# A change to a kernel

A Trainium2 kernel in raw Bass. Each change is traced through the code before it is run; then its result is given, and at the end why.

## The inputs

From the reference program:

~~~python
kernel_name = 'mk_perceiver_d1_seqx_r4_3c84a5'
~~~

The reference program's inputs, by name, type and shape:

~~~text
x: float32 [1, 128, 256]
ctx_1024: float32 [1, 12544, 256]
L0_xattn_Wq: float32 [256, 256]
L0_xattn_bq: float32 [256]
L0_xattn_Wk: float32 [256, 256]
L0_xattn_bk: float32 [256]
L0_xattn_Wv: float32 [256, 256]
L0_xattn_bv: float32 [256]
L0_xattn_Wo: float32 [256, 256]
L0_xattn_bo: float32 [256]
L0_attn_wg_w: float32 [256, 256]
L0_attn_wg_b: float32 [256]
L0_attn_wq_w: float32 [256, 256]
L0_attn_wq_b: float32 [256]
L0_attn_wk_w: float32 [256, 256]
L0_attn_wk_b: float32 [256]
L0_attn_wv_w: float32 [256, 256]
L0_attn_wv_b: float32 [256]
L0_attn_out_w: float32 [256, 256]
L0_attn_out_b: float32 [256]
L0_ffn_attn_norm_w: float32 [256]
L0_ffn_ffn_norm_w: float32 [256]
L0_ffn_wq: float32 [256, 256]
L0_ffn_wk: float32 [256, 256]
L0_ffn_wv: float32 [256, 256]
L0_ffn_wo: float32 [256, 256]
L0_ffn_router_w: float32 [256, 8]
L0_ffn_w1: float32 [8, 256, 512]
L0_ffn_w3: float32 [8, 256, 512]
L0_ffn_w2: float32 [8, 512, 256]
L0_ffn_freqs_cis: float32 [512, 16]
~~~

## The kernel

This version passes the check below. Parts that the changes do not touch are left out, as marked.

~~~python
from contextlib import ExitStack
import concourse.bass as bass
from concourse import mybir
F32 = mybir.dt.float32
F32R = mybir.dt.float32r
I32 = mybir.dt.int32
ALU = mybir.AluOpType
ACT = mybir.ActivationFunctionType
AX_X = mybir.AxisListType.X
P = 128
D = 256
DC = D // P
H = 16
HD = D // H
VW = HD + 1
PAIRS = H // 2
KEYS = 12544
BLOCKS = 7
CHUNKS = KEYS // P // BLOCKS
STEPS = CHUNKS // 2
HALF = CHUNKS // 2
GROUPS = 4
GH = H // GROUPS
EXPERTS = 8
INNER = 512
IC = INNER // P
SCALE = 0.25
MASKED = -4.0e9
EPS_LN, EPS_RMS, EPS_Z = 1e-5, 1e-6, 1e-6
WEIGHTS = ["xq", "xk", "xv", "xo", "aq", "ak", "av", "ag", "ao", "fq", "fk", "fv", "fo"]
BIASES = ["bxq", "bxk", "bxv", "bxo", "baq", "bak", "bav", "bag", "bao", "anw", "fnw"]
C_ID, C_BM, C_CA, C_HM, C_MM, C_LT = 0, 128, 256, 384, 392, 408
C_N = C_LT + EXPERTS * EXPERTS
COUNTING = [
    "ch_ready",
    "cl_ready",
    "kv_done",
    "kvf_ready",
    "kh_ready",
    "kl_ready",
    "val_ready",
    "kt_done",
    "kt_ready",
    "mx_done",
    "mx_read",
    "curmax_ready",
    "mparts_ready",
    "mt_done",
    "qmat_ready",
    "bmax_ready",
    "sc_done",
    "exp_ready",
    "pv_done",
    "part_ready",
]
ONCE = [
    "pool_setup", "dve_ident", "dve_pvzero", "act_wkvh", "dve_wkvl",
    "dve_xn", "pe_xnT", "dve_xnT", "pe_q", "dve_qparts", "pe_qT", "dve_qmat", "act_qmat",
    "dve_dmax", "act_bw", "pe_partT", "dve_partT_read",
    "dve_att", "pe_attT", "dve_attT", "pe_xo",
    "dve_a_xn", "pe_a_xnT", "dve_a_xnT", "pe_a_proj", "dve_a_neg", "act_a_exp", "dve_a_qkv",
    "pe_a_qT", "pe_a_kv", "dve_a_kvr", "pe_a_num", "dve_a_out", "pe_a_outT", "dve_a_outT", "pe_a_o",
# ... lines 63 to 69 left out
LOADS = ["ld_x", "ld_const", "ld_q", "ld_kv", "ld_ctx0", "ld_ctx1", "ld_small", "ld_experts0",
         "ld_experts1", "ld_experts2", "ld_experts3", "experts_loaded", "stored"]
def perceiver_layer(nc, dr, out):
    ctx = ExitStack()
    with ctx:
        def sb(name, shape, dt=F32):
            return ctx.enter_context(nc.sbuf_tensor(name, shape, dt))
        S = {n: ctx.enter_context(nc.semaphore(n)) for n in COUNTING + ONCE + LOADS + ["dve_chain"]}
        x = sb("x_in", [P, D])
        w = {n: sb("w_" + n, [P, DC, D]) for n in WEIGHTS}
        router = sb("router", [P, DC, EXPERTS])
        bias = sb("bias", [P, len(BIASES), D])
        const = sb("const", [P, C_N])
        freqs = sb("freqs", [P, HD])
        ident_r = sb("ident_r", [P, P], F32R)
        ones = sb("ones", [P, 1])
        parts = sb("parts", [P, BLOCKS, GROUPS * P])
        bmax = sb("bmax", [P, BLOCKS, H])
        small = sb("small", [P, 512])
        xn = sb("xn", [P, D])
        xnT = sb("xnT", [P, DC, P])
        ARENA = 142 * 1024
        at = [(nc.sbuf_base + 31) // 32 * 32]
        arena_end = at[0] + ARENA
        sb("arena", [P, ARENA // 4])
        arena_start = at[0]
        def place(name, shape, dt=F32):
            size = 4
            for n in shape[1:]:
                size *= n
            h = nc.alloc_sbuf_tensor_at(name, shape, dt, offset=at[0])
            at[0] += (size + 31) // 32 * 32
            assert at[0] <= arena_end, (name, at[0] - arena_end)
            return h
        kT = place("kT", [P, STEPS, PAIRS, 2 * P], F32R)
        ctxT = place("ctxT", [P, CHUNKS, DC, P])
        kparts = [place(f"kparts{i}", [P, PAIRS, P], F32R) for i in range(2)]
# ... lines 107 to 110 left out
        kbias = place("kbias", [P, 2, D])
        probs = [place(f"probs{i}", [P, GH, P]) for i in range(GROUPS)]
        qmat = place("qmat", [P, H, P], F32R)
        qparts = place("qparts", [P, H, 96], F32R)
        stepmax = place("stepmax", [P, STEPS, H])
        curmax = place("curmax", [P, H])
        maxparts = place("maxparts", [P, P], F32R)
        at[0] = arena_start
        w3 = place("w3", [P, EXPERTS, DC, INNER])
# ... lines 120 to 126 left out
        kbd = place("kbd", [P, DC, H // DC, P])
        oT = place("oT", [P, GROUPS, P])
        vaug = place("vaug", [P, H, VW])
        kvr = place("kvr", [P, DC, P + H // DC])
# ... lines 131 to 133 left out
        B = [ctx.enter_context(nc.psum_tensor(f"bank{i}", [P, 512], F32)) for i in range(8)]
        kv_bank, kt_bank, mx_bank, sc_bank, pv_bank = B[0], B[1], B[2:4], B[4:7], B[7]
        ident = const[:, C_ID:C_ID + P]
        def kv_of(j):
            return sc_bank[2] if j % CHUNKS == 1 else kv_bank
        def bv(first, n=1):
            i = BIASES.index(first)
            return bias[:, i:i + n, :]
        def per_head(v, n):
            return v.unsqueeze(2).broadcast_to([v.shape[0], v.shape[1], n])
        def over_heads(v, n):
            return v.unsqueeze(1).broadcast_to([v.shape[0], n, v.shape[1]])
        block = ctx.enter_context(nc.Block())
        @block.sync
        def _(sp):
            def ctx_load(b, half):
                if not isinstance(b, int) or b > 0:
                    sp.wait_ge(S["cl_ready"], b * CHUNKS - CHUNKS + HALF * (half + 1))
                sp.dma_start(ctxT[:, HALF * half:HALF * (half + 1), :, :],
                             dr["ctxT"][b, half]).then_inc(S[f"ld_ctx{half}"], 16)
            def weight(name):
                return w[name][:, :, :], dr["w_" + name].rearrange("(c p) n -> p c n", p=P)
            sp.dma_start(x[:, :], dr["x"]).then_inc(S["ld_x"], 16)
            sp.dma_start(const[:, :], dr["const"]).then_inc(S["ld_const"], 16)
            sp.dma_start(*weight("xq")).then_inc(S["ld_q"], 16)
            for n, name in enumerate(BIASES):
                sp.dma_start(bias[:, n, :], dr[name].partition_broadcast(P)).then_inc(S["ld_q"], 16)
            sp.dma_start(*weight("xk")).then_inc(S["ld_kv"], 16)
            sp.dma_start(*weight("xv")).then_inc(S["ld_kv"], 16)
            ctx_load(0, 0)
            ctx_load(0, 1)
            for name in WEIGHTS[3:]:
                sp.dma_start(*weight(name)).then_inc(S["ld_small"], 16)
            sp.dma_start(router[:, :, :], dr["router"].rearrange("(c p) n -> p c n", p=P)).then_inc(S["ld_small"], 16)
            sp.dma_start(freqs[:, :], dr["freqs"][0:P, :]).then_inc(S["ld_small"], 16)
            with sp.Fori(1, BLOCKS, 1) as b:
                ctx_load(b, 0)
                ctx_load(b, 1)
            sp.wait_ge(S["pv_done"], BLOCKS * CHUNKS * GROUPS)
            sp.wait_ge(S["part_ready"], BLOCKS)
            for e in range(0, EXPERTS, 2):
                for big, name in ((w1, "w1"), (w3, "w3")):
                    for c in range(DC):
                        sp.dma_start(big[:, e:e + 2, c, :],
                                     dr[name][e:e + 2, c * P:(c + 1) * P, :].rearrange("e p n -> p e n")
                                     ).then_inc(S[f"ld_experts{e // 2}"], 16)
                for i in range(2):
                    sp.dma_start(w2[:, e + i, :, :], dr["w2"][e + i].rearrange("(c p) n -> p c n", p=P)
                                 ).then_inc(S[f"ld_experts{e // 2}"], 16)
            for m in range(EXPERTS // 2):
                sp.wait_ge(S[f"ld_experts{m}"], 16 * (2 * DC + 2))
                sp.sem_inc(S["experts_loaded"], 1)
            sp.wait_ge(S["dve_fin"], 1)
            sp.dma_start(out, fin[:, :]).then_inc(S["stored"], 16)
            sp.wait_ge(S["stored"], 16)
        @block.gpsimd
        def _(pool):
            pool.memset(ones[:, :], 1.0)
            pool.memset(val[:, :, :, HD:VW], 1.0)
            pool.memset(qparts[:, :, :].bitcast(F32), 0.0)
            pool.memset(maxparts[:, :].bitcast(F32), 0.0)
            for i in range(2):
                last = pool.memset(kparts[i][:, :, 96:P].bitcast(F32), 1.0)
            last.then_inc(S["pool_setup"], 1)
            pool.wait_ge(S["ld_q"], 16 * (1 + len(BIASES)))
            def context_low(b, j):
                n = b * CHUNKS + j
                pool.wait_ge(S["ch_ready"], n + 1)
                pool.tensor_tensor(cparts[j % 2][:, 1, :, :], ctxT[:, j % CHUNKS, :, :],
                                   cparts[j % 2][:, 0, :, :].bitcast(F32), ALU.subtract
                                   ).then_inc(S["cl_ready"], 1)
            def low_parts(n, i):
                pool.wait_ge(S["kh_ready"], n + 1)
                pool.tensor_tensor(
                    kparts[i][:, :, 32:64],
                    kvf[i][:, 0, :].rearrange("p (a c) -> p a c", c=32),
                    kparts[i][:, :, 0:32].bitcast(F32), ALU.subtract).then_inc(S["kl_ready"], 1)
            def values(b, j):
                if not isinstance(b, int) or b > 0:
                    pool.wait_ge(S["pv_done"], b * (CHUNKS * GROUPS) - (CHUNKS - j - 1) * GROUPS)
                pool.tensor_tensor(
                    val[:, j, :, 0:HD],
                    kvf[j % 2][:, 1, :].rearrange("p (h d) -> p h d", d=HD),
                    bv("bxv")[:, 0, :].rearrange("p (h d) -> p h d", d=HD), ALU.add).then_inc(S["val_ready"], 1)
            def steps(b, last):
                for s in range(STEPS):
                    if s > 0:
                        values(b, 2 * s - 1)
                    low_parts(b * CHUNKS + 2 * s + 1, 1)
                    if not (last and s == STEPS - 1):
                        context_low(b, 2 * s + 3)
                    values(b, 2 * s)
                    if not (last and s == STEPS - 1):
                        low_parts(b * CHUNKS + 2 * s + 2, 0)
                    if not (last and s >= STEPS - 2):
                        context_low(b, 2 * s + 4)
                values(b, CHUNKS - 1)
# ... lines 231 to 233 left out
            context_low(0, 2)
            steps(0, False)
            with pool.Fori(1, BLOCKS - 1, 1) as b:
                steps(b, False)
            steps(BLOCKS - 1, True)
        @block.scalar
        def _(act):
            def context_high(b, j):
                n = b * CHUNKS + j
                act.wait_ge(S[f"ld_ctx{j % CHUNKS // HALF}"], (b + j // CHUNKS) * 16 + 16)
                if not isinstance(b, int) or n >= 2:
                    act.wait_ge(S["kv_done"], n - 1)
                act.activation(cparts[j % 2][:, 0, :, :], ctxT[:, j % CHUNKS, :, :], ACT.Copy
                               ).then_inc(S["ch_ready"], 1)
            act.wait_ge(S["ld_kv"], 32)
            for i, name in enumerate(("xk", "xv")):
                last = act.activation(wkv[:, 0, :, i * D:(i + 1) * D], w[name][:, :, :], ACT.Copy)
            last.then_inc(S["act_wkvh"], 1)
            context_high(0, 0)
            context_high(0, 1)
            act.wait_ge(S["pe_qT"], GROUPS)
            for g in (1, 3):
                act.activation(qmat[0:96, GH * g:GH * (g + 1), :],
                               B[2 + g][0:96, :].rearrange("p (h q) -> p h q", q=P), ACT.Copy
                               ).then_inc(S["act_qmat"], 1)
            def high_parts(n, i):
                act.wait_ge(S["kvf_ready"], n + 1)
                if not isinstance(n, int) or n >= 2:
                    act.wait_ge(S["kt_done"], 2 * n - 2)
                for seg in (0, 2):
                    last = act.activation(kparts[i][:, :, 32 * seg:32 * seg + 32],
                                          kvf[i][:, 0, :].rearrange("p (a c) -> p a c", c=32), ACT.Copy)
                last.then_inc(S["kh_ready"], 1)
            def exponentials(c, k):
                for k in (k, k + 1):
                    n = c * (CHUNKS * GROUPS) + k
                    act.wait_ge(S["sc_done"], n + 1)
                    if k >= GROUPS:
                        act.wait_ge(S["pv_done"], n - (GROUPS - 1))
                    act.activation(probs[k % GROUPS][:, :, :],
                                   sc_bank[k % 3][:, :].rearrange("p (h q) -> p h q", q=P), ACT.Exp
                                   ).then_inc(S["exp_ready"], 1)
            def steps(b, first, last):
                for s in range(STEPS):
                    if not first:
                        exponentials(b - 1, 8 * s)
                        exponentials(b - 1, 8 * s + 2)
                    high_parts(b * CHUNKS + 2 * s + 1, 1)
                    if not (last and s == STEPS - 1):
                        context_high(b, 2 * s + 3)
                    if not first:
                        exponentials(b - 1, 8 * s + 4)
                        exponentials(b - 1, 8 * s + 6)
                    if not (last and s == STEPS - 1):
                        high_parts(b * CHUNKS + 2 * s + 2, 0)
                    if not (last and s >= STEPS - 2):
                        context_high(b, 2 * s + 4)
            act.wait_ge(S["pool_setup"], 1)
            high_parts(0, 0)
            context_high(0, 2)
            steps(0, True, False)
            with act.Fori(1, BLOCKS - 1, 1) as b:
                steps(b, False, False)
            steps(BLOCKS - 1, False, True)
            for k in range(0, CHUNKS * GROUPS, 2):
                exponentials(BLOCKS - 1, k)
            act.wait_ge(S["dve_dmax"], 1)
            act.activation(bmax[:, :, :], bmax[:, :, :], ACT.Exp).then_inc(S["act_bw"], 1)
            act.wait_ge(S["dve_a_neg"], 1)
            act.activation(tc[:, :], tc[:, :], ACT.Exp)
            act.activation(tb[:, D:2 * D], tb[:, D:2 * D], ACT.Exp, scale=-1.0).then_inc(S["act_a_exp"], 1)
            for g in range(GROUPS):
                act.wait_ge(S["dve_c_sub"], g + 1)
                act.activation(sm[:, GH * g:GH * (g + 1), :], sm[:, GH * g:GH * (g + 1), :], ACT.Exp,
                               scale=SCALE).then_inc(S["act_c_exp"], 1)
            for g in (1, 3):
                act.wait_ge(S["pe_c_pT"], g + 1)
                act.activation(pT[:, GH * g:GH * (g + 1), :],
                               B[g][:, :].rearrange("p (h q) -> p h q", q=P), ACT.Copy).then_inc(S["act_c_pT"], 1)
            act.wait_ge(S["dve_m_sub"], 1)
            act.activation(small[:, 8:16], small[:, 8:16], ACT.Exp).then_inc(S["act_m_exp"], 1)
            def expert(e, i):
                act.wait_ge(S["pe_m_h"], e + 1)
                if not isinstance(e, int) or e >= 2:
                    act.wait_ge(S["dve_m_g"], e - 1)
                act.activation(sig[i], B[i][:, :], ACT.Sigmoid).then_inc(S["act_m_sig"], 1)
                act.wait_ge(S["pe_m_gT"], e + 1)
                if not isinstance(e, int) or e >= 2:
                    act.wait_ge(S["pe_m_down"], e - 1)
                act.activation(gT[i], B[4 + i][:, :], ACT.Copy).then_inc(S["act_m_gT"], 1)
            sig = [sm[:, 4 * i:4 * i + 4, :].rearrange("p a b -> p (a b)") for i in range(2)]
            gT = [pT[:, 4 * i:4 * i + 4, :].rearrange("p a b -> p (a b)") for i in range(2)]
# ... lines 326 to 331 left out
        def _(pe):
            def transpose_d(src, bank, done):
                for c in range(DC):
                    last = pe.transpose(bank[:, c * P:(c + 1) * P], src[:, c * P:(c + 1) * P], ident)
                last.then_inc(S[done], 1)
            def project(srcT, names, bank):
                for i, name in enumerate(names):
                    for c in range(DC):
                        last = pe.matmul(bank[:, i * D:(i + 1) * D], srcT[:, c, :], w[name][:, c, :],
                                         start=(c == 0), stop=(c == DC - 1))
                return last
# ... lines 343 to 346 left out
            pe.wait_ge(S["ld_q"], 16 * (1 + len(BIASES)))
            project(xnT, ["xq"], B[1]).then_inc(S["pe_q"], 1)
            pe.wait_ge(S["dve_qparts"], 1)
            pe.wait_ge(S["dve_ident"], 1)
            pe.wait_ge(S["pool_setup"], 1)
            for g in range(GROUPS):
                for h in range(GH):
                    last = pe.transpose(B[2 + g][0:96, h * P:(h + 1) * P].bitcast(F32R), qparts[:, GH * g + h, :],
                                        ident_r[:, :])
                last.then_inc(S["pe_qT"], 1)
            def keys_values(b, j, some=None):
                n = b * CHUNKS + j
                products = [(a, v, c) for a, v in ((0, 0), (1, 0), (0, 1)) for c in range(DC)]
                if some != 1:
                    pe.wait_ge(S["cl_ready"], n + 1)
                    if j % CHUNKS == 2:
                        pe.wait_ge(S["kvf_ready"], n - 1)
                    elif j != 1 and j != CHUNKS + 1 and j > 0:
                        pe.wait_ge(S["kvf_ready"], n)
                bank = kv_of(j)
                for i, (a, v, c) in enumerate(products):
                    if some is None or i // (len(products) // 2) == some:
                        last = pe.matmul(bank[:, :], cparts[j % 2][:, a, c, :], wkv[:, v, c, :],
                                         start=(i == 0), stop=(i == len(products) - 1))
                if some != 0:
                    last.then_inc(S["kv_done"], 1)
            def turn_keys(b, j, u):
                n = b * CHUNKS + j
                if u == 0:
                    pe.wait_ge(S["kl_ready"], n + 1)
                if u == 1 or not isinstance(b, int) or n > 0:
                    pe.wait_ge(S["kt_ready"], 2 * n + u)
                for p in range(PAIRS // 2):
                    last = pe.transpose(kt_bank[:, p * P:(p + 1) * P].bitcast(F32R),
                                        kparts[j % 2][:, u * (PAIRS // 2) + p, :], ident_r[:, :])
                last.then_inc(S["kt_done"], 1)
            def max_scores(b, s, v):
                m = b * (8 * STEPS) + (8 * s + v)
                pe.wait_ge(S["kt_ready"], b * (2 * CHUNKS) + 4 * s + (3 if v < 4 else 4))
                if not isinstance(b, int) or m >= 2:
                    pe.wait_ge(S["mx_read"], m - 1)
                for a in range(2):
                    last = pe.matmul(mx_bank[v % 2][:, a * 2 * P:(a + 1) * 2 * P], qmat[0:96, 2 * v + a, :],
                                     kT[0:96, s, v, :], start=True, stop=True)
                last.then_inc(S["mx_done"], 1)
            def turn_max(b):
                pe.wait_ge(S["mparts_ready"], b * 2 + 2)
                pe.transpose(mx_bank[0][:, 0:P].bitcast(F32R), maxparts[:, :], ident_r[:, :]).then_inc(S["mt_done"], 1)
            def scores(c, k):
                for k in (k, k + 1):
                    n, g = c * (CHUNKS * GROUPS) + k, k % GROUPS
                    if k < GROUPS:
                        pe.wait_ge(S["qmat_ready"], c * GROUPS + (g + 1))
                    if k >= 3:
                        pe.wait_ge(S["exp_ready"], n - 2)
                    j = k // GROUPS
                    for i in range(2):
                        p = 2 * g + i
                        last = pe.matmul(sc_bank[k % 3][:, i * 2 * P:(i + 1) * 2 * P],
                                         kT[:, j // 2, p, (j % 2) * P:(j % 2 + 1) * P],
                                         qmat[:, 2 * p:2 * p + 2, :], start=True, stop=True)
                    last.then_inc(S["sc_done"], 1)
            def weighted_values(c, k):
                for k in (k, k + 1):
                    j, g = k // GROUPS, k % GROUPS
                    pe.wait_ge(S["exp_ready"], c * (CHUNKS * GROUPS) + k + 1)
                    if g == 0:
                        pe.wait_ge(S["val_ready"], c * CHUNKS + (j + 1))
                    for r in range(GH):
                        last = pe.matmul(pv_bank[32 * r:32 * r + VW, g * P:(g + 1) * P], val[:, j, GH * g + r, :],
                                         probs[g][:, r, :], start=(k == 0), stop=(j == CHUNKS - 1),
                                         skip_group_check=True)
                    last.then_inc(S["pv_done"], 1)
            def quarter(b, s, i, first, last):
                k = 8 * s + 2 * i
                if not first:
                    scores(b - 1, k)
                    if k > 0:
                        weighted_values(b - 1, k - 2)
                turn_keys(b, 2 * s + i // 2, i % 2)
                ms, v = (s, 2 * i - 4) if i >= 2 else (s - 1, 2 * i + 4)
                if ms >= 0 and i != 2:
                    max_scores(b, ms, v)
                if i == 0 and s > 0:
                    keys_values(b, 2 * s + 1)
                if i == 2 and s > 0 and not (last and s == STEPS - 1):
                    keys_values(b, 2 * s + 2)
                if ms >= 0 and i == 2:
                    max_scores(b, ms, v)
                if ms >= 0:
                    max_scores(b, ms, v + 1)
            def steps(b, first, last):
                for s in range(STEPS):
                    for i in range(4):
                        quarter(b, s, i, first, last)
                if not last:
                    keys_values(b, CHUNKS + 1, 0)
                max_scores(b, STEPS - 1, 4)
                if not last:
                    keys_values(b, CHUNKS + 1, 1)
                max_scores(b, STEPS - 1, 5)
                if not first:
                    weighted_values(b - 1, 8 * STEPS - 2)
                max_scores(b, STEPS - 1, 6)
                max_scores(b, STEPS - 1, 7)
                if not last:
                    keys_values(b, CHUNKS + 2)
                turn_max(b)
            pe.wait_ge(S["dve_wkvl"], 2)
            pe.wait_ge(S["dve_pvzero"], 1)
            pe.wait_ge(S["dve_qmat"], 2)
            pe.wait_ge(S["act_qmat"], 2)
            for j in range(3):
                keys_values(0, j)
            steps(0, True, False)
            with pe.Fori(1, BLOCKS - 1, 1) as b:
                steps(b, False, False)
            steps(BLOCKS - 1, False, True)
            for k in range(0, 8 * STEPS, 2):
                scores(BLOCKS - 1, k)
                if k > 0:
                    weighted_values(BLOCKS - 1, k - 2)
            weighted_values(BLOCKS - 1, 8 * STEPS - 2)
            pe.wait_ge(S["part_ready"], BLOCKS)
            for b in range(BLOCKS):
                if b >= 2:
                    pe.wait_ge(S["dve_partT_read"], b - 1)
                for g in range(GROUPS):
                    last = pe.transpose(B[5 + b % 2][:, g * P:(g + 1) * P], parts[:, b, g * P:(g + 1) * P], ident)
                last.then_inc(S["pe_partT"], 1)
            pe.wait_ge(S["dve_att"], 1)
            transpose_d(xn, B[0], "pe_attT")
            pe.wait_ge(S["dve_attT"], 1)
            pe.wait_ge(S["ld_small"], 16 * (len(WEIGHTS) - 3 + 2))
            project(xnT, ["xo"], B[1]).then_inc(S["pe_xo"], 1)
            pe.wait_ge(S["dve_a_xn"], 1)
            transpose_d(xn, B[0], "pe_a_xnT")
            pe.wait_ge(S["dve_a_xnT"], 1)
            project(xnT, ["aq", "ak"], B[1]).then_inc(S["pe_a_proj"], 1)
            project(xnT, ["av", "ag"], B[2]).then_inc(S["pe_a_proj"], 1)
            pe.wait_ge(S["dve_a_qkv"], 1)
            transpose_d(ta, B[3], "pe_a_qT")
            for c in range(DC):
                pe.matmul(B[4][:, c * D:c * D + P], ta[:, D + c * P:D + (c + 1) * P], tb[:, c * P:(c + 1) * P],
                          start=True, stop=True)
                last = pe.matmul(B[4][:, c * D + P:c * D + P + 1], ta[:, D + c * P:D + (c + 1) * P], ones[:, :],
                                 start=True, stop=True)
            last.then_inc(S["pe_a_kv"], 1)
            pe.wait_ge(S["dve_a_kvr"], 1)
            for c in range(DC):
                last = pe.matmul(B[5][:, c * D:c * D + P + H // DC], xnT[:, c, :], kvr[:, c, :], start=True, stop=True)
            last.then_inc(S["pe_a_num"], 1)
            pe.wait_ge(S["dve_a_out"], 1)
            transpose_d(xn, B[0], "pe_a_outT")
            pe.wait_ge(S["dve_a_outT"], 1)
            project(xnT, ["ao"], B[1]).then_inc(S["pe_a_o"], 1)
            pe.wait_ge(S["dve_c_xn"], 1)
            transpose_d(xn, B[0], "pe_c_xnT")
            pe.wait_ge(S["dve_c_xnT"], 1)
            project(xnT, ["fq", "fk"], B[1]).then_inc(S["pe_c_proj"], 1)
            project(xnT, ["fv"], B[2]).then_inc(S["pe_c_proj"], 1)
            pe.wait_ge(S["dve_c_qk"], 1)
            for c in range(2 * DC):
                last = pe.transpose(B[3][:, c * P:(c + 1) * P], ta[:, c * P:(c + 1) * P], ident)
            last.then_inc(S["pe_c_qkT"], 1)
            for c in range(DC):
                pe.wait_ge(S["dve_c_kbd"], c + 1)
                for u in range(2):
                    pe.matmul(B[4 + 2 * c + u][:, :], xnT[:, c, :], kbd[:, c, GH * u:GH * (u + 1), :],
                              start=True, stop=True).then_inc(S["pe_c_scores"], 1)
            for g in range(GROUPS):
                pe.wait_ge(S["act_c_exp"], g + 1)
                for h in range(GH):
                    last = pe.transpose(B[g][:, h * P:(h + 1) * P], sm[:, GH * g + h, :], ident)
                last.then_inc(S["pe_c_pT"], 1)
            pe.wait_ge(S["dve_c_pT"], 2)
# ... lines 523 to 534 left out
            pe.wait_ge(S["dve_c_attT"], 1)
            project(xnT, ["fo"], B[1]).then_inc(S["pe_c_proj_o"], 1)
            pe.wait_ge(S["dve_m_t"], 1)
            transpose_d(xn, B[0], "pe_m_tT")
# ... lines 539 to 542 left out
            def up(m, i):
                e = m * 2 + i
                pe.wait_ge(S["experts_loaded"], m + 1)
                if not isinstance(e, int) or e >= 2:
                    pe.wait_ge(S["dve_m_g"], e - 1)
                for bank, big in ((B[i], w1), (B[2 + i], w3)):
                    for c in range(DC):
                        last = pe.matmul(bank[:, :], xnT[:, c, :], big[:, e, c, :], start=(c == 0), stop=(c == DC - 1))
                last.then_inc(S["pe_m_h"], 1)
            def turn(e, i):
                pe.wait_ge(S["dve_m_g"], e + 1)
                if not isinstance(e, int) or e >= 2:
                    pe.wait_ge(S["act_m_gT"], e - 1)
                for k in range(IC):
                    last = pe.transpose(B[4 + i][:, k * P:(k + 1) * P], sm[:, 8 + 4 * i + k, :], ident)
                last.then_inc(S["pe_m_gT"], 1)
            def down(e, i, first, final):
                pe.wait_ge(S["act_m_gT"], e + 1)
                for k in range(IC):
                    last = pe.matmul(B[6][:, 0:D], pT[:, 4 * i + k, :], w2[:, e, k, :],
                                     start=(first and k == 0), stop=(final and k == IC - 1))
                last.then_inc(S["pe_m_down"], 1)
                if final:
                    return last
# ... lines 567 to 580 left out
        def _(dve):
            links = [0]
            def link(ins):
                links[0] += 1
                ins.then_inc(S["dve_chain"], 1)
                dve.wait_ge(S["dve_chain"], links[0])
            def rsqrt(v, y, tmp):
                link(dve.tensor_scalar(tmp.bitcast(I32), v.bitcast(I32), 1, None, ALU.logical_shift_right))
                link(dve.tensor_scalar(y.bitcast(I32), tmp.bitcast(I32), -1.0, float(0x5F3759DF), ALU.mult, ALU.add))
                for _ in range(3):
                    link(dve.scalar_tensor_tensor(tmp, y, y, v, ALU.mult, ALU.mult))
                    link(dve.tensor_scalar(tmp, tmp, -0.5, 1.5, ALU.mult, ALU.add))
                    link(dve.tensor_tensor(y, y, tmp, ALU.mult))
            def layernorm(dst, src):
                link(dve.bn_stats(small[:, 0:6], src))
                link(dve.bn_aggr(small[:, 6:8], small[:, 0:6]))
                link(dve.tensor_scalar(small[:, 7:8], small[:, 7:8], EPS_LN, None, ALU.add))
                rsqrt(small[:, 7:8], small[:, 8:9], small[:, 9:10])
                return dve.tensor_scalar(dst, src, small[:, 6:7], small[:, 8:9], ALU.subtract, ALU.mult)
            def rmsnorm(dst, src, weight, tmp):
                link(dve.tensor_tensor(tmp, src, src, ALU.mult))
                link(dve.tensor_reduce(small[:, 0:1], tmp, AX_X, ALU.add))
                link(dve.tensor_scalar(small[:, 1:2], small[:, 0:1], 1.0 / D, EPS_RMS, ALU.mult, ALU.add))
                rsqrt(small[:, 1:2], small[:, 2:3], small[:, 3:4])
                return dve.scalar_tensor_tensor(dst, src, small[:, 2:3], weight, ALU.mult, ALU.mult)
            def turned(dst, bank, pe_signal, signal):
                dve.wait_ge(S[pe_signal], 1)
                dve.tensor_copy(dst[:, :, :], bank[:, 0:D].rearrange("p (c n) -> p c n", n=P)).then_inc(S[signal], 1)
# ... lines 609 to 611 left out
            dve.wait_ge(S["ld_const"], 16)
            dve.tensor_copy(ident_r[:, :], ident).then_inc(S["dve_ident"], 1)
            turned(xnT, B[0], "pe_xnT", "dve_xnT")
            dve.wait_ge(S["ld_q"], 16 * (1 + len(BIASES)))
# ... lines 616 to 623 left out
            for seg in (0, 32):
                for a in range(2):
                    last = dve.tensor_scalar(qp4[:, :, a, seg + HD * a:seg + HD * (a + 1)], q4[:, :, a, :],
                                             SCALE, None, ALU.mult)
            link(last)
            for a in range(2):
# ... lines 630 to 632 left out
            for g in (0, 2):
                dve.wait_ge(S["pe_qT"], g + 1)
                dve.tensor_copy(qmat[0:96, GH * g:GH * (g + 1), :],
                                B[2 + g][0:96, :].rearrange("p (h q) -> p h q", q=P)).then_inc(S["dve_qmat"], 1)
            dve.wait_ge(S["act_qmat"], 2)
            dve.memset(pv_bank[:, :], 0.0).then_inc(S["dve_pvzero"], 1)
            dve.wait_ge(S["act_wkvh"], 1)
            for i, name in enumerate(("xk", "xv")):
                dve.tensor_tensor(wkv[:, 1, :, i * D:(i + 1) * D], w[name][:, :, :],
                                  wkv[:, 0, :, i * D:(i + 1) * D].bitcast(F32), ALU.subtract
                                  ).then_inc(S["dve_wkvl"], 1)
            def kv_out(b, j):
                n, i = b * CHUNKS + j, j % 2
                dve.wait_ge(S["kv_done"], n + 1)
                if not isinstance(n, int) or n >= 2:
                    dve.wait_ge(S["val_ready"], n - 1)
                    dve.wait_ge(S["kl_ready"], n - 1)
                dve.tensor_tensor(kvf[i][:, :, :], kv_of(j)[:, :].rearrange("p (s n) -> p s n", s=2),
                                  kbias[:, :, :], ALU.add).then_inc(S["kvf_ready"], 1)
            def keys_out(b, j, u):
                dve.wait_ge(S["kt_done"], b * (2 * CHUNKS) + (2 * j + u + 1))
                dve.tensor_copy(kT[:, j // 2, 4 * u:4 * u + 4, (j % 2) * P:(j % 2 + 1) * P],
                                kt_bank[:, :].rearrange("p (a k) -> p a k", k=P)).then_inc(S["kt_ready"], 1)
            def step_max(b, s, v):
                dve.wait_ge(S["mx_done"], b * (8 * STEPS) + (8 * s + v + 1))
                dve.tensor_reduce(stepmax[:, s, 2 * v:2 * v + 2],
                                  mx_bank[v % 2][:, :].rearrange("p (a k) -> p a k", a=2), AX_X, ALU.max
                                  ).then_inc(S["mx_read"], 1)
            def block_max(b):
                dve.wait_ge(S["mx_read"], b * (8 * STEPS) + 8 * STEPS)
                dve.tensor_reduce(curmax[:, :], stepmax[:, :, :].rearrange("p s h -> p h s"), AX_X, ALU.max
                                  ).then_inc(S["curmax_ready"], 1)
                dve.wait_ge(S["curmax_ready"], b + 1)
                dve.tensor_scalar(maxparts[:, 96:96 + H], curmax[:, :], -1.0, None, ALU.mult
                                  ).then_inc(S["mparts_ready"], 1)
                dve.wait_ge(S["mparts_ready"], b * 2 + 1)
                dve.scalar_tensor_tensor(maxparts[:, 96 + H:P], curmax[:, :], -1.0,
                                         maxparts[:, 96:96 + H].bitcast(F32), ALU.mult, ALU.subtract
                                         ).then_inc(S["mparts_ready"], 1)
                dve.tensor_scalar(bmax[:, b, :], curmax[:, :], 1.0, None, ALU.mult).then_inc(S["bmax_ready"], 1)
            def max_rows(b, g):
                if g == 0:
                    dve.wait_ge(S["mt_done"], b + 1)
                dve.tensor_tensor(qmat[96:P, GH * g:GH * (g + 1), :],
                                  over_heads(mx_bank[0][96:P, 0:P], GH),
                                  per_head(const[96:P, C_MM + GH * g:C_MM + GH * (g + 1)], P), ALU.mult
                                  ).then_inc(S["qmat_ready"], 1)
            def part_out(c):
                dve.wait_ge(S["pv_done"], c * (CHUNKS * GROUPS) + CHUNKS * GROUPS)
                dve.tensor_scalar(parts[:, c, :], pv_bank[:, :], 1.0, None, ALU.mult).then_inc(S["part_ready"], 1)
            def quarter(b, s, i, last):
                keys_out(b, 2 * s + i // 2, i % 2)
                ms, v = (s, 2 * i - 4) if i >= 2 else (s - 1, 2 * i + 4)
                if ms >= 0 and i != 2:
                    step_max(b, ms, v)
                if i == 0 and s > 0:
                    kv_out(b, 2 * s + 1)
                if i == 2 and not (last and s == STEPS - 1):
                    kv_out(b, 2 * s + 2)
                if ms >= 0 and i == 2:
                    step_max(b, ms, v)
                if ms >= 0:
                    step_max(b, ms, v + 1)
            def steps(b, first, last):
                for s in range(STEPS):
                    for i in range(4):
                        quarter(b, s, i, last)
                for v in range(4, 8):
                    step_max(b, STEPS - 1, v)
                block_max(b)
                max_rows(b, 0)
                max_rows(b, 1)
                if not last:
                    kv_out(b, CHUNKS + 1)
                if not first:
                    part_out(b - 1)
                max_rows(b, 2)
                max_rows(b, 3)
            kv_out(0, 0)
            kv_out(0, 1)
            steps(0, True, False)
            with dve.Fori(1, BLOCKS - 1, 1) as b:
                steps(b, False, False)
            steps(BLOCKS - 1, False, True)
            part_out(BLOCKS - 1)
            dve.wait_ge(S["bmax_ready"], BLOCKS)
            link(dve.tensor_reduce(small[:, 16:32], bmax[:, :, :].rearrange("p b h -> p h b"), AX_X, ALU.max))
            dve.tensor_tensor(bmax[:, :, :], bmax[:, :, :], over_heads(small[:, 16:32], BLOCKS), ALU.subtract
                              ).then_inc(S["dve_dmax"], 1)
            dve.wait_ge(S["act_bw"], 1)
            merged = ta[:, 0:H * VW].rearrange("p (h v) -> p h v", v=VW)
            piece = tb[:, 0:H * VW].rearrange("p (h v) -> p h v", v=VW)
            for b in range(BLOCKS):
                dve.wait_ge(S["pe_partT"], b + 1)
                bank = B[5 + b % 2][:, :].rearrange("p (h v) -> p h v", v=32)[:, :, 0:VW]
                ins = dve.tensor_tensor(merged if b == 0 else piece, bank, per_head(bmax[:, b, :], VW), ALU.mult)
                ins.then_inc(S["dve_partT_read"], 1)
                dve.wait_ge(S["dve_partT_read"], b + 1)
# ... lines 731 to 742 left out
            link(dve.tensor_tensor(ta[:, :].rearrange("p (s n) -> p s n", s=2),
                                   B[1][:, :].rearrange("p (s n) -> p s n", s=2), bv("baq", 2), ALU.add))
            dve.tensor_scalar(tc[:, :], ta[:, :], 0.0, None, ALU.min)
            dve.wait_ge(S["pe_a_proj"], 2)
            dve.tensor_tensor(tb[:, :].rearrange("p (s n) -> p s n", s=2),
                              B[2][:, :].rearrange("p (s n) -> p s n", s=2), bv("bav", 2), ALU.add
                              ).then_inc(S["dve_a_neg"], 1)
            dve.wait_ge(S["act_a_exp"], 1)
            dve.scalar_tensor_tensor(ta[:, :], ta[:, :], 0.0, tc[:, :], ALU.max, ALU.add).then_inc(S["dve_a_qkv"], 1)
            link(dve.tensor_scalar(tb[:, D:2 * D], tb[:, D:2 * D], 1.0, None, ALU.add))
            dve.reciprocal(tc[:, 0:D], tb[:, D:2 * D])
            dve.wait_ge(S["pe_a_qT"], 1)
            dve.tensor_copy(xnT[:, :, :], B[3][:, 0:D].rearrange("p (c n) -> p c n", n=P))
            dve.wait_ge(S["pe_a_kv"], 1)
            for c in range(DC):
                dve.tensor_tensor(kvr[:, c, 0:P], B[4][:, c * D:c * D + P], const[:, C_BM:C_BM + P], ALU.mult)
                last = dve.tensor_scalar(kvr[:, c, P:P + H // DC], const[:, C_HM:C_HM + H // DC],
                                         B[4][:, c * D + P:c * D + P + 1], None, ALU.mult)
            last.then_inc(S["dve_a_kvr"], 1)
            dve.wait_ge(S["pe_a_num"], 1)
# ... lines 763 to 797 left out
            for c in range(DC):
                dve.tensor_tensor(kbd[:, c, :, :], over_heads(B[3][:, D + c * P:D + (c + 1) * P], H // DC),
                                  per_head(const[:, C_HM:C_HM + H // DC], P), ALU.mult).then_inc(S["dve_c_kbd"], 1)
            for g in range(GROUPS):
                s4 = sm[:, GH * g:GH * (g + 1), :]
# ... lines 803 to 826 left out
            E = EXPERTS
# ... lines 828 to 847 left out
            def gated(e, i):
                sig = sm[:, 4 * i:4 * i + 4, :].rearrange("p a b -> p (a b)")
                g = sm[:, 8 + 4 * i:12 + 4 * i, :].rearrange("p a b -> p (a b)")
                dve.wait_ge(S["act_m_sig"], e + 1)
                if not isinstance(e, int) or e >= 2:
                    dve.wait_ge(S["pe_m_gT"], e - 1)
                dve.tensor_tensor(sig, sig, B[i][:, :], ALU.mult).then_inc(S["dve_m_w"], 1)
                dve.wait_ge(S["dve_m_w"], e + 1)
                dve.scalar_tensor_tensor(g, sig, share[:, e, :], B[2 + i][:, :], ALU.mult, ALU.mult
                                         ).then_inc(S["dve_m_g"], 1)
# ... lines 858 to 864 left out
MATRICES = {"w_xq": ("L0_xattn_Wq", True), "w_xk": ("L0_xattn_Wk", True), "w_xv": ("L0_xattn_Wv", True),
# ... lines 866 to 870 left out
VECTORS = {"bxq": "L0_xattn_bq", "bxk": "L0_xattn_bk", "bxv": "L0_xattn_bv", "bxo": "L0_xattn_bo",
           "baq": "L0_attn_wq_b", "bak": "L0_attn_wk_b", "bav": "L0_attn_wv_b", "bag": "L0_attn_wg_b",
           "bao": "L0_attn_out_b", "anw": "L0_ffn_attn_norm_w", "fnw": "L0_ffn_ffn_norm_w"}
def constants(np):
    c = np.zeros((P, C_N), np.float32)
    i = np.arange(P)
    c[:, C_ID:C_ID + P] = np.eye(P)
    c[:, C_BM:C_BM + P] = i[:, None] // HD == i[None, :] // HD
    c[:, C_CA:C_CA + P] = np.where(i[:, None] >= i[None, :], 0.0, MASKED)
    c[:, C_HM:C_HM + P // HD] = i[:, None] // HD == np.arange(P // HD)[None, :]
    c[96:, C_MM:C_MM + H] = np.arange(32)[:, None] % H == np.arange(H)[None, :]
    e = np.arange(EXPERTS)
    c[:, C_LT:] = (e[None, :] < e[:, None]).reshape(1, -1)
    return c
def kernel(**inputs):
# ... lines 886 to 898 left out
    dr = {n: nc.dram_tensor(f"in_{n}", a.shape, mybir.dt.from_np(a.dtype), kind="ExternalInput").ap()
          for n, a in arrays.items()}
    out = nc.dram_tensor("out", (P, D), F32, kind="ExternalOutput").ap()
# ... lines 902 to 905 left out
~~~

## The check

Each version is built for the chip and then run in the instruction-level simulator with its race detector on. The run must end, and the outputs must be finite and agree with the reference within bounds. A version can fail by a data race, a semaphore race, a deadlock, NaN or inf, wrong values, a read of memory that it has not written, or a refusal by the build. The simulator fills memory that was never written with NaN and refuses most reads of bytes that still belong to an earlier tile.

## Change 1, to the kernel above

~~~diff
--- before.py
+++ after.py
@@ -47,6 +47,7 @@
     "mparts_ready",
     "mt_done",
     "qmat_ready",
+    "qmat1_ready",
     "bmax_ready",
     "sc_done",
     "exp_ready",
@@ -83,7 +84,7 @@
         freqs = sb("freqs", [P, HD])
         ident_r = sb("ident_r", [P, P], F32R)
         ones = sb("ones", [P, 1])
-        parts = sb("parts", [P, BLOCKS, GROUPS * P])
+        parts = sb("parts", [P, BLOCKS + 1, GROUPS * P])
         bmax = sb("bmax", [P, BLOCKS, H])
         small = sb("small", [P, 512])
         xn = sb("xn", [P, D])
@@ -170,7 +171,7 @@
                 ctx_load(b, 0)
                 ctx_load(b, 1)
             sp.wait_ge(S["pv_done"], BLOCKS * CHUNKS * GROUPS)
-            sp.wait_ge(S["part_ready"], BLOCKS)
+            sp.wait_ge(S["part_ready"], BLOCKS + 1)
             for e in range(0, EXPERTS, 2):
                 for big, name in ((w1, "w1"), (w3, "w3")):
                     for c in range(DC):
@@ -264,8 +265,19 @@
                     last = act.activation(kparts[i][:, :, 32 * seg:32 * seg + 32],
                                           kvf[i][:, 0, :].rearrange("p (a c) -> p a c", c=32), ACT.Copy)
                 last.then_inc(S["kh_ready"], 1)
-            def exponentials(c, k):
+            def max_rows(b):
+                for h in range(GH, 2 * GH):
+                    if h == GH:
+                        act.wait_ge(S["mt_done"], b + 1)
+                    last = act.activation(qmat[96:P, h, :], mx_bank[0][96:P, 0:P], ACT.Copy,
+                                          scale=const[96:P, C_MM + h:C_MM + h + 1])
+                last.then_inc(S["qmat1_ready"], 1)
+            def part_out(c):
+                act.activation(parts[:, c, :], pv_bank[:, :], ACT.Copy).then_inc(S["part_ready"], 1)
+            def exponentials(c, k, part=None):
                 for k in (k, k + 1):
+                    if k == 1 and part is not None:
+                        part_out(part)
                     n = c * (CHUNKS * GROUPS) + k
                     act.wait_ge(S["sc_done"], n + 1)
                     if k >= GROUPS:
@@ -276,9 +288,12 @@
             def steps(b, first, last):
                 for s in range(STEPS):
                     if not first:
-                        exponentials(b - 1, 8 * s)
+                        exponentials(b - 1, 8 * s, b - 1 if s == 0 else None)
+                        if s > 0:
+                            exponentials(b - 1, 8 * s + 2)
+                    high_parts(b * CHUNKS + 2 * s + 1, 1)
+                    if not first and s == 0:
                         exponentials(b - 1, 8 * s + 2)
-                    high_parts(b * CHUNKS + 2 * s + 1, 1)
                     if not (last and s == STEPS - 1):
                         context_high(b, 2 * s + 3)
                     if not first:
@@ -288,6 +303,7 @@
                         high_parts(b * CHUNKS + 2 * s + 2, 0)
                     if not (last and s >= STEPS - 2):
                         context_high(b, 2 * s + 4)
+                max_rows(b)
             act.wait_ge(S["pool_setup"], 1)
             high_parts(0, 0)
             context_high(0, 2)
@@ -296,7 +312,9 @@
                 steps(b, False, False)
             steps(BLOCKS - 1, False, True)
             for k in range(0, CHUNKS * GROUPS, 2):
-                exponentials(BLOCKS - 1, k)
+                exponentials(BLOCKS - 1, k, BLOCKS - 1 if k == 0 else None)
+            act.wait_ge(S["pv_done"], BLOCKS * CHUNKS * GROUPS)
+            part_out(BLOCKS)
             act.wait_ge(S["dve_dmax"], 1)
             act.activation(bmax[:, :, :], bmax[:, :, :], ACT.Exp).then_inc(S["act_bw"], 1)
             act.wait_ge(S["dve_a_neg"], 1)
@@ -392,13 +410,17 @@
             def turn_max(b):
                 pe.wait_ge(S["mparts_ready"], b * 2 + 2)
                 pe.transpose(mx_bank[0][:, 0:P].bitcast(F32R), maxparts[:, :], ident_r[:, :]).then_inc(S["mt_done"], 1)
-            def scores(c, k):
+            def scores(c, k, kv=True):
                 for k in (k, k + 1):
                     n, g = c * (CHUNKS * GROUPS) + k, k % GROUPS
-                    if k < GROUPS:
-                        pe.wait_ge(S["qmat_ready"], c * GROUPS + (g + 1))
+                    if k == 1:
+                        pe.wait_ge(S["qmat1_ready"], c + 1)
+                    elif k < GROUPS:
+                        pe.wait_ge(S["qmat_ready"], c * (GROUPS - 1) + max(1, g))
                     if k >= 3:
                         pe.wait_ge(S["exp_ready"], n - 2)
+                    elif k == 2 and kv:
+                        pe.wait_ge(S["kvf_ready"], c * CHUNKS + CHUNKS + 2)
                     j = k // GROUPS
                     for i in range(2):
                         p = 2 * g + i
@@ -409,6 +431,8 @@
             def weighted_values(c, k):
                 for k in (k, k + 1):
                     j, g = k // GROUPS, k % GROUPS
+                    if k == 0:
+                        pe.wait_ge(S["part_ready"], c + 1)
                     pe.wait_ge(S["exp_ready"], c * (CHUNKS * GROUPS) + k + 1)
                     if g == 0:
                         pe.wait_ge(S["val_ready"], c * CHUNKS + (j + 1))
@@ -429,10 +453,13 @@
                     max_scores(b, ms, v)
                 if i == 0 and s > 0:
                     keys_values(b, 2 * s + 1)
-                if i == 2 and s > 0 and not (last and s == STEPS - 1):
-                    keys_values(b, 2 * s + 2)
-                if ms >= 0 and i == 2:
+                if i == 2:
+                    project = s > 0 and not (last and s == STEPS - 1)
+                    if project:
+                        keys_values(b, 2 * s + 2, 0)
                     max_scores(b, ms, v)
+                    if project:
+                        keys_values(b, 2 * s + 2, 1)
                 if ms >= 0:
                     max_scores(b, ms, v + 1)
             def steps(b, first, last):
@@ -463,16 +490,16 @@
                 steps(b, False, False)
             steps(BLOCKS - 1, False, True)
             for k in range(0, 8 * STEPS, 2):
-                scores(BLOCKS - 1, k)
+                scores(BLOCKS - 1, k, False)
                 if k > 0:
                     weighted_values(BLOCKS - 1, k - 2)
             weighted_values(BLOCKS - 1, 8 * STEPS - 2)
-            pe.wait_ge(S["part_ready"], BLOCKS)
+            pe.wait_ge(S["part_ready"], BLOCKS + 1)
             for b in range(BLOCKS):
                 if b >= 2:
                     pe.wait_ge(S["dve_partT_read"], b - 1)
                 for g in range(GROUPS):
-                    last = pe.transpose(B[5 + b % 2][:, g * P:(g + 1) * P], parts[:, b, g * P:(g + 1) * P], ident)
+                    last = pe.transpose(B[5 + b % 2][:, g * P:(g + 1) * P], parts[:, b + 1, g * P:(g + 1) * P], ident)
                 last.then_inc(S["pe_partT"], 1)
             pe.wait_ge(S["dve_att"], 1)
             transpose_d(xn, B[0], "pe_attT")
@@ -677,9 +704,6 @@
                                   over_heads(mx_bank[0][96:P, 0:P], GH),
                                   per_head(const[96:P, C_MM + GH * g:C_MM + GH * (g + 1)], P), ALU.mult
                                   ).then_inc(S["qmat_ready"], 1)
-            def part_out(c):
-                dve.wait_ge(S["pv_done"], c * (CHUNKS * GROUPS) + CHUNKS * GROUPS)
-                dve.tensor_scalar(parts[:, c, :], pv_bank[:, :], 1.0, None, ALU.mult).then_inc(S["part_ready"], 1)
             def quarter(b, s, i, last):
                 keys_out(b, 2 * s + i // 2, i % 2)
                 ms, v = (s, 2 * i - 4) if i >= 2 else (s - 1, 2 * i + 4)
@@ -687,10 +711,10 @@
                     step_max(b, ms, v)
                 if i == 0 and s > 0:
                     kv_out(b, 2 * s + 1)
-                if i == 2 and not (last and s == STEPS - 1):
-                    kv_out(b, 2 * s + 2)
-                if ms >= 0 and i == 2:
+                if i == 2:
                     step_max(b, ms, v)
+                    if not (last and s == STEPS - 1):
+                        kv_out(b, 2 * s + 2)
                 if ms >= 0:
                     step_max(b, ms, v + 1)
             def steps(b, first, last):
@@ -700,21 +724,16 @@
                 for v in range(4, 8):
                     step_max(b, STEPS - 1, v)
                 block_max(b)
-                max_rows(b, 0)
-                max_rows(b, 1)
+                for g in (0, 2, 3):
+                    max_rows(b, g)
                 if not last:
                     kv_out(b, CHUNKS + 1)
-                if not first:
-                    part_out(b - 1)
-                max_rows(b, 2)
-                max_rows(b, 3)
             kv_out(0, 0)
             kv_out(0, 1)
             steps(0, True, False)
             with dve.Fori(1, BLOCKS - 1, 1) as b:
                 steps(b, False, False)
             steps(BLOCKS - 1, False, True)
-            part_out(BLOCKS - 1)
             dve.wait_ge(S["bmax_ready"], BLOCKS)
             link(dve.tensor_reduce(small[:, 16:32], bmax[:, :, :].rearrange("p b h -> p h b"), AX_X, ALU.max))
             dve.tensor_tensor(bmax[:, :, :], bmax[:, :, :], over_heads(small[:, 16:32], BLOCKS), ALU.subtract
~~~

### Trace

1. Hunks in order.
- Adds semaphore `qmat1_ready`. `parts` grows from 7 to 8 slots (+2048 B). SP waits `part_ready` 8.
- ACT gains `max_rows` (heads 4..7 of `qmat[96:P]`, reads `mx_bank[0]` and `const`) and `part_out` (reads `pv_bank`, writes `parts`). `exponentials` gets `part`; at s=0 `high_parts` moves before exponentials 2,3; the tail adds a final copy.
- PE `scores` has new wait values and a `kvf_ready` wait at k=2. `weighted_values` waits `part_ready` at k=0. `keys_values` is split around `max_scores` at i=2. The transposes read `parts[:, b + 1]`.
- DVE loses `part_out` and group 1 of `max_rows`. `kv_out` moves after `step_max` at i=2.

2. Space. CHUNKS is 14, STEPS 7. Printed tensors: x 1024, weights 26624, router 64, bias 11264, const 1888, freqs 64, ident_r 512, ones 32, parts 16384, bmax 448, small 2048, xn 1024, xnT 1024, arena 145408. The sum is 207808 B. The Trainium skill (SBUF) leaves about 208 KiB, so about 5,000 B remain. It fits.

3. Are the `parts` indices right? `part_out(c)` runs before block c's first weighted values, so slot 0 holds the zeroed bank, slot c holds block c-1, and `part_out(BLOCKS)` puts block 6 into slot 7. The transposes read b+1 = 1..7. Increments: c = 0 (first Fori trip, b=1) to 4, then 5 in `steps(6)`, 6 in the tail loop, and the last one, 8 in all. SP and PE both wait 8. Consistent.

4. Does ACT read `pv_bank` before block c-1 has finished? `part_out` has no `pv_done` wait inside blocks. It follows `act.wait_ge(S["sc_done"], n + 1)` with n = 56c. PE issues `weighted_values(c - 1, 54)` before `turn_max(c)`, and `scores(c, 0)` after it. The skill (TensorE) states that matmuls complete in program order, so `sc_done` 56c+1 implies all earlier pv matmuls are complete. For c=0 the zero memset is ordered through PE's `dve_pvzero` wait. The tail waits `pv_done` 392 itself. The next write, pv k=0, waits `part_ready` c+1. Both sides are ordered.

5. `qmat_ready` counts. DVE increments three times per block (g = 0, 2, 3). PE waits 3c+1 at k=0, 3c+2 at k=2, 3c+3 at k=3: block 0 gives 1,2,3 and block 6 gives 19,20,21. k=1 waits `qmat1_ready` c+1, incremented once on the last of four in-order activations. Scores k=1 has g=1, p=2,3, heads 4..7, exactly the heads ACT writes. k=5 needs no new wait.

6. ACT `max_rows` values. Column `C_MM + h` is 1 where partition%16 == h, the same mask as DVE's. The input is PSUM fp32 at partition 96, the output is F32R in SBUF as in ACT's other copies, and the scale is a `[32,1]` pointer, which ScalarE accepts. `const` was loaded before PE's transposes could run (`dve_ident` follows `ld_const`), and `mt_done` carries that. Old readers of these rows, block b-1's scores, precede `turn_max(b)` in PE order. Right bytes, right time.

7. Is `mx_bank[0]` overwritten while read? The first `max_scores` of block b+1 comes at s=0, i=2; its `mx_read` wait says nothing about `max_rows`. Before it, scores k=0..3 have waited all three `qmat_ready` and `qmat1_ready`. Both readers are finished.

8. Do ACT and DVE collide in `mx_bank[0]`? Both wait `mt_done` b+1 and then read `mx_bank[0][96:P, 0:P]`: DVE for g=0,2,3, ACT for heads 4..7. No semaphore orders them. The skill (PSUM) says that two engines on one bank × quadrant collide, read against read included, with error 1004 and wrong data. This is a true hazard on the chip in every block. Whether the simulator's race detector counts two reads of unchanged bytes is not fixed by anything printed; as a memory race there is no write in the pair. The suspicion stays open.

9. `sc_bank[2]` is the bank for `kv_of(15)`. `kv_out(b, 15)` now follows all of DVE's `max_rows`, so `qmat_ready` no longer covers its read. The new wait `kvf_ready` c*14+16 is exactly n+1 for n = 14c+15, placed before scores k=2. For block 6 no such `kv_out` exists and the tail passes `False`. Inside steps, c reaches at most 5, whose `kv_out(5, 15)` runs.

10. Deadlock at the block boundary. ACT's `max_rows(b)` waits for `turn_max(b)`. PE before that needs exponentials of b-1 (issued), `cl_ready` 14b+17 (Pool, from `context_high(b, 16)`, issued before) and `kvf_ready` 14b+15 (DVE at s=6, i=2). DVE `kv_out(b, 15)` needs `val_ready` and `kl_ready` 14b+14. Pool's `values(b, 13)` waits `pv_done` 56b, met by `weighted_values(b - 1, 54)`, issued before `turn_max`. No cycle.

11. Start of the next block (c = b-1). PE k=0, k=1, turn, k=2 on `kvf_ready` 14c+16, k=3 on exp 0, then pv k=0 on `part_ready`. ACT does exp 0, `part_out`, exp 1, then `high_parts(14b+1)`, waiting `kvf_ready` 14b+2, the same number 14c+16, and `kt_done` 28b, already met. Then exp 2,3. DVE supplies `kvf_ready` without needing PE's later work. It proceeds.

12. The i=2 reorder. PE: kv products 0..2, max v=0, products 3..5 with `kv_done`, max v=1. DVE: `step_max` 0, `kv_out(2s+2)`, `step_max` 1. For s=3: half 0 waits `kvf_ready` 14b+8, given by `kv_out(7)` at i=0. Max v=1 waits `mx_read` m-1, met by previous-step reads and v=0's predecessor. At s=0 `kv_out(b, 2)` now waits for max v=0; PE reaches that through `kl_ready` 14b+2, from `kv_out(b-1, 15)`, not from chunk 2. The accumulation stays in `kv_bank`, with start only at i==0. The local name `project` shadows the function only inside `quarter`.

13. Removed DVE `part_out` waits. SP used the last one as proof that DVE had left the arena. DVE's last arena work is `curmax`→`bmax` and `max_rows(6, 3)`, whose `qmat_ready` gates scores and so `pv_done` 392. `ta`/`tb` writes follow `pe_partT`, which follows `part_ready` 8. The overlay is safe; placements in lines 120 to 126 are left out.

14. Weighing. Counts, cycles and values close. The riskiest access is the unordered pair of ACT and DVE reads of `mx_bank[0]` in step 8, a real chip hazard but a read pair without a write. The riskiest write-related access, ACT's `pv_bank` copy, closes with the `sc_done` wait and PE order. The forecast is a pass, with a bank-conflict report as the main alternative.

Verdict before the run: it passes the check (chance of passing: 66 in 100).

### Result

The version failed with a data race.

~~~text
PsumBankConflict: PSUM bank conflict (core 0): Activation READ(bank2) and the earlier DVE READ(bank2) both use PSUM bank 2, partitions 96-127, and nothing orders them: the earlier instruction is DVE instruction #138 and engine Activation is only synchronized with DVE instructions through #134.
Prior Instruction I-5480 : DVE TensorTensor out=[dt.float32r@qmat_64_set+198144:[[2048, 32], [1, 512]]] in=[dt.float32@bank2_set+49152:[[512, 32], [0, 4], [1, 128]], dt.float32@const_set+45716:[[472, 32], [1, 4], [0, 128]]] op=AluOpType.mult  update:S[qmat_ready]++1
Current Instruction I-613 : ACT Activation wait:S[mt_done]>=1 out=[dt.float32r@qmat_64_set+197120:[[2048, 32], [1, 128]]] in=[dt.float32@bank2_set+49152:[[512, 32], [1, 128]], 0, dt.float32@const_set+45708:[[472, 32], [1, 1]], 0] func=ActivationFunctionType.Copy 
~~~

## Trying a fix

Step 8 found it: Activation's head 4 copy, gated only by `mt_done`, meets DVE #138, the g=3 `max_rows`, on bank 2, partitions 96-127. DVE #134 is the second `mparts_ready` increment. ACT must wait for the third `qmat_ready` increment of each block.

~~~diff
--- before.py
+++ after.py
@@ -270,4 +270,5 @@
                     if h == GH:
                         act.wait_ge(S["mt_done"], b + 1)
+                        act.wait_ge(S["qmat_ready"], b * (GROUPS - 1) + (GROUPS - 1))
                     last = act.activation(qmat[96:P, h, :], mx_bank[0][96:P, 0:P], ACT.Copy,
                                           scale=const[96:P, C_MM + h:C_MM + h + 1])
~~~

DVE increments `qmat_ready` three times per block, so counts 3 to 21 place its three bank reads before ACT's four. Those DVE reads need `mt_done` and no later ACT work, so no cycle forms. The next write to bank 2 follows `qmat1_ready` through scores k=1. No space is added. The remaining risk is a second conflict hidden behind the first, likeliest around `pv_bank` or `sc_bank[2]`, where the counts nevertheless close. Chance of passing: 88 in 100.

The patched version passed the check.

The run confirms that counts 3 to 21 close the conflict and that no second fault shows under the check; the patched version was not run on a chip. It cures the fault. It gives up any overlap of ACT's `max_rows` copies with DVE's three, and leaves the `mt_done` wait redundant. "ACT must wait" is too strong: giving ACT a transposed copy in another bank would also separate the readers.

## Why change 1 failed

The deciding rule is from the Trainium skill (PSUM): two engines may not use one bank × quadrant at the same time, reads against reads included. A shared wait on the PE transpose places each reader after it, and neither reader after the other.

In the kernel before the change, all four groups of `max_rows` ran on DVE's single in-order queue.

On a chip, overlapping reads would raise `PSUM_COLLISION`, status 1004, and mostly return wrong data.

The trace in hindsight. Step 8 reached the exact pair and cited the right rule. It then left it open with "as a memory race there is no write in the pair". It assumed without support that the checker might need a write. The check's printed list names a data race without exempting a pair of reads, and the skill names reads against reads.

Step 14 then ranked a hazard it called real below a pass, and named the ordered `pv_bank` copy as the riskiest write-related access. Step 7 is correct but covers only later writes to the bank, not the two readers against each other.

The recount of the others holds: 207808 B in step 2, eight `part_ready` increments in step 3, and the `qmat_ready` and `kvf_ready` values in steps 5 and 9. The patched version passed without touching any of them.

To carry over. When two of TensorE, ScalarE and VectorE use one PSUM bank, look for a chain of semaphore waits that puts one engine's access after the other's on each shared bank × quadrant, even if both only read. The chain may run through a third engine. A common wait on the PE producer does not order the two readers.
